# Source-row gathers on the Pool queue: paced in pairs of tiles, with one running completion semaphore in place of one per slot

A Trainium2 kernel in raw Bass, reviewed for correctness before it was run.

## The reference

~~~python
import numpy as np
import jax
import jax.numpy as jnp
def _softmax(x, axis=-1):
    return jax.nn.softmax(x, axis=axis)
def _gelu(x):
    return jax.nn.gelu(x, approximate=True)
def _silu(x):
    return jax.nn.silu(x)
def _sigmoid(x):
    return jax.nn.sigmoid(x)
def _layernorm(x, axis=-1, eps=1e-05):
    m = jnp.mean(x, axis=axis, keepdims=True)
    v = jnp.var(x, axis=axis, keepdims=True)
    return (x - m) / jnp.sqrt(v + eps)
def _scatter_add(tgt, idx, src, axis=0):
    return tgt.at[idx].add(src)
def _segment_sum(src, seg, n):
    return jax.ops.segment_sum(src, seg, n)
kernel_name = 'mk_gnn_resnorm_d1_gnn_r8_304728'
def setup_inputs(seed: int=0):
    np.random.seed(seed)
    _w = jnp.asarray
    def _rec_inputs():
        import jax
        import jax.numpy as jnp
        _gk = jax.random.key(seed)
        x = -0.000202 + 1 * jax.random.normal(jax.random.fold_in(_gk, 1), (12500, 64), jnp.float32)
        src = jax.random.randint(jax.random.fold_in(_gk, 2), (400000,), 0, 12500, jnp.int32)
        dst = jax.random.randint(jax.random.fold_in(_gk, 3), (400000,), 0, 12500, jnp.int32)
        _o = jnp.argsort(dst, stable=True)
        src = src[_o]
        dst = dst[_o]
        edge_attr_16 = 0.000196303 + 1.00016 * jax.random.normal(jax.random.fold_in(_gk, 11), (400000, 16), jnp.float32)
        return (x, src, dst, edge_attr_16)
    x, src, dst, edge_attr_16 = _rec_inputs()
    def _L0_gnn_setup():
        import jax, jax.numpy as jnp
        import numpy as np
        N_NODES = 12500
        N_EDGES = 200000
        HIDDEN = 64
        EDGE_DIM = 16
        key = jax.random.key(seed)
        ks = jax.random.split(key, 9)
        x = jax.random.normal(ks[0], (N_NODES, HIDDEN), dtype=jnp.float32)
        edge_index = jax.random.randint(ks[1], (2, N_EDGES), 0, N_NODES, dtype=jnp.int32)
        edge_attr = jax.random.normal(ks[2], (N_EDGES, EDGE_DIM), dtype=jnp.float32)
        s1 = 1.0 / np.sqrt(HIDDEN * 2 + EDGE_DIM)
        s2 = 1.0 / np.sqrt(HIDDEN)
        s3 = 1.0 / np.sqrt(HIDDEN * 2)
        W1 = jax.random.uniform(ks[3], (HIDDEN * 2 + EDGE_DIM, HIDDEN), jnp.float32, -s1, s1)
        b1 = jax.random.uniform(ks[4], (HIDDEN,), jnp.float32, -s1, s1)
        W2 = jax.random.uniform(ks[5], (HIDDEN, HIDDEN), jnp.float32, -s2, s2)
        b2 = jax.random.uniform(ks[6], (HIDDEN,), jnp.float32, -s2, s2)
        W3 = jax.random.uniform(ks[7], (HIDDEN * 2, HIDDEN), jnp.float32, -s3, s3)
        b3 = jax.random.uniform(ks[8], (HIDDEN,), jnp.float32, -s3, s3)
        return {'x': x, 'edge_index': edge_index, 'edge_attr': edge_attr, 'W1': W1, 'b1': b1, 'W2': W2, 'b2': b2, 'W3': W3, 'b3': b3}
    _L0_gnn_all = _L0_gnn_setup()
    _L0_gnn_in = {k: v for k, v in _L0_gnn_all.items() if k in ('W1', 'b1', 'W2', 'b2', 'W3', 'b3')}
    del _L0_gnn_all
    return {'x': x, 'src': src, 'dst': dst, 'edge_attr_16': edge_attr_16, 'L0_gnn_W1': _L0_gnn_in['W1'], 'L0_gnn_b1': _L0_gnn_in['b1'], 'L0_gnn_W2': _L0_gnn_in['W2'], 'L0_gnn_b2': _L0_gnn_in['b2'], 'L0_gnn_W3': _L0_gnn_in['W3'], 'L0_gnn_b3': _L0_gnn_in['b3']}
def reference(x, src, dst, edge_attr_16, L0_gnn_W1, L0_gnn_b1, L0_gnn_W2, L0_gnn_b2, L0_gnn_W3, L0_gnn_b3):
    import jax
    import jax.numpy as jnp
    def _L0_gnn_ref(x, edge_index, edge_attr, W1, b1, W2, b2, W3, b3):
        import jax, jax.numpy as jnp
        import numpy as np
        N_NODES = 12500
        N_EDGES = 200000
        HIDDEN = 64
        EDGE_DIM = 16
        src, dst = (edge_index[0], edge_index[1])
        m_in = jnp.concatenate([x[src], x[dst], edge_attr], axis=-1)
        h = jax.nn.silu(m_in @ W1 + b1)
        messages = jax.nn.silu(h @ W2 + b2)
        agg = jax.ops.segment_sum(messages, dst, num_segments=x.shape[0])
        node_in = jnp.concatenate([x, agg], axis=-1)
        return jax.nn.silu(node_in @ W3 + b3)
    edge_index = jnp.stack([src, dst])
    x = _layernorm(x + _L0_gnn_ref(x, edge_index, edge_attr_16, L0_gnn_W1, L0_gnn_b1, L0_gnn_W2, L0_gnn_b2, L0_gnn_W3, L0_gnn_b3), axis=-1)
    return x
_drawn_inputs = setup_inputs
def setup_inputs(seed=0):
    import zlib
    import numpy as np
    out = dict(_drawn_inputs(seed))
    spreads = {}
    factors = {}
    for name, (base, spread) in spreads.items():
        noise = np.random.default_rng([zlib.crc32(name.encode()), seed]).standard_normal(out[name].shape)
        drawn = base * np.exp(spread * noise) if base else spread * noise
        out[name] = jnp.asarray(drawn.astype(out[name].dtype))
    for name, factor in factors.items():
        out[name] = (out[name] * factor).astype(out[name].dtype)
    return out
~~~

## The kernel before

This version passed the check below.

Parts that the change does not touch are left out, as marked.

~~~python
import concourse.bass as bass
import concourse.mybir as mybir
from contextlib import ExitStack
def gnn_layer(nc, x, src, dst, edge_attr, W1, b1, W2, b2, W3, b3, out):
    F32, I32, F32R = mybir.dt.float32, mybir.dt.int32, mybir.dt.float32r
    ALU, ACT, AX = mybir.AluOpType, mybir.ActivationFunctionType, mybir.AxisListType
    P = 128
    N, H = x.shape
    E, D = edge_attr.shape
    T = 8
    HT = T // 2
    G = P * T
    FULL = E // G
    TT = (E - FULL * G) // P
    assert 0 < TT < T and E == FULL * G + TT * P and 2 * H == P and T * D == P
    NG = FULL + 1
    WIN = P - H - D
    LASTW = N - WIN
    IOTA = slice(WIN, 2 * WIN)
    OH, XS, EA = slice(0, WIN), slice(WIN, WIN + H), slice(WIN + H, P)
    NT = -(-N // P)
    NPAD = NT * P
    N0 = (NT - 1) * P
    NREM = N - N0
    EPS = 1e-5
    C = HT * P
    B = 24
    BODIES = FULL // B
    S = 12
    CH = 8
    RING = 3
    NW = 6
    LEAD = 3
    CHUNKS = FULL // CH
    assert B % S == 0 and B == CH * RING and B % NW == 0 and FULL - CHUNKS * CH < CH - 1 and FULL > BODIES * B
    LT = B * G * N // (E * P)
    LN = LT * P
    PER_GROUP = LN // B
    LOTS = BODIES - 1
    LAST_T = NT - LOTS * LT
    SETTLED = 4
    LOT_READ, LOT_SUM, LOT_ZC, LOT_SILU, LOT_MEAN, LOT_SQ, LOT_STD, LOT_NORM, LOT_STORE = 8, 9, 10, 11, 12, 13, 14, 15, 17
    assert LN % B == 0 and LAST_T == T and LT < T and SETTLED <= LOT_READ
    QF = FULL // P
    QR = FULL - QF * P
    Q = QF + 1
    PER_BODY = 12
    PICKED = T - 1
    PARTS = 2
    HB = C // H
    ROUNDS = 2
    PLACES = ROUNDS * HB
    SETS = -(-NT // PLACES)
    PLACE_MASK = P * (PLACES - 1)
    PIECES = [(r, c) for r in range(ROUNDS) for c in range(SETS) if c * PLACES + r * HB < NT]
    NP = len(PIECES)
    assert P * PLACES * (1 << (SETS - 1).bit_length()) > NPAD and PER_BODY % 2 == 0
    AFTER_SUMS, AFTER_SECOND, AFTER_FIRST = range(3)
    SPOTS = 3 * B
    def spot(piece):
        return piece * SPOTS // (PER_BODY * NP)
    KEY_MASK = sum(P * PLACES << i for i in range((SETS - 1).bit_length())) + P - 1
    BEGUN = [spot(i * NP) for i in range(PER_BODY)]
    HALF = [spot(i * NP + sum(r == 0 for r, _ in PIECES) - 1) for i in range(PER_BODY)]
    ENDED = [spot(i * NP + NP - 1) for i in range(PER_BODY)]
    KEYED = [min(h + 1, e) for h, e in zip(HALF, ENDED)]
    TARGET = [e // 3 + 3 for e in ENDED]
    assert len(set(t % B for t in TARGET)) == PER_BODY and max(TARGET) < B + S
    FIRST_PICK, BODY_OF = min(TARGET), {t % B: i for i, t in enumerate(TARGET)}
    def picked(g):
        i = BODY_OF.get(g % B)
        return i is not None and 0 <= (g - TARGET[i]) // B < BODIES
    def tiles_of(g):
        return TT if g == FULL else T - picked(g)
    def rows_landed(k, v):
        def upto(g):
            return sum(tiles_of(h) for h in range(g % S, g + 1, S))
        if isinstance(k, int):
            return 16 * upto(k * B + v)
        each = upto(2 * B + v) - upto(B + v)
        assert all(upto(q * B + v) == upto(B + v) + (q - 1) * each for q in range(1, BODIES) if q * B + v < FULL)
        return k * (16 * each) + 16 * (upto(B + v) - each)
    ctx = ExitStack()
    with ctx:
        def sb(name, shape, dt=F32):
            return ctx.enter_context(nc.sbuf_tensor(name, shape, dt))
        def pb(name, banks=()):
            return ctx.enter_context(nc.psum_tensor(name, [P, *banks, C], F32))
        def sem(name):
            return ctx.enter_context(nc.semaphore(name))
        node_d = nc.dram_tensor("node_terms", [NPAD, 2 * H], F32, kind="Internal").ap()
        sums = sb("sums", [P, NPAD])
        parts = sb("parts", [P, PARTS, NT, H], F32R)
        edge_in = sb("edge_in", [P, S, T, P])
        src_i = sb("src_i", [P, RING, CH, T], I32)
        dst_i = sb("dst_i", [P, RING, CH, T], I32)
        ea = sb("ea", [P, RING, CH, T * D])
        dst_g = sums[:, 0:Q * G].bitcast(I32).rearrange("p (q e) -> p q e", e=G)
        xs = sums[:, Q * G:Q * G + NT * H].rearrange("p (k f) -> p k f", f=H)
        at_first, at_last = (sums[:, Q * G + NT * H + i * G:Q * G + NT * H + (i + 1) * G] for i in range(2))
        assert (Q + 2) * G + NT * H <= NPAD
        ident = sb("ident", [P, P])
        iota = sb("iota", [P, P])
        ones = sb("ones", [P, P])
        zero_col = sb("zero_col", [P, 1])
        w_in = sb("w_in", [P, NW, H])
# ... lines 107 to 123 left out
        flags_i = sb("flags_i", [2, 1], I32)
        tail_dst = sb("tail_dst", [P, TT], I32)
        tail_ends = sb("tail_ends", [P, 2, TT])
        ends = sb("ends", [P, Q + 1])
        ends_all = sb("ends_all", [P, 1])
# ... lines 129 to 142 left out
        every = sb("every", [P, H])
        pair = sb("pair", [P, 2, 2, H])
        lot_T = sb("lot_T", [P, LN])
        y = sb("y", [P, T, H])
# ... lines 147 to 158 left out
        s_zeroed = sem("zeroed")
        s_ident = sem("ident_made")
        s_const = sem("iotas_made")
        s_dst_g = sem("dst_g_loaded")
        s_x = sem("x_loaded")
        s_w = sem("weights_loaded")
        s_chk = sem("check_step")
        s_base = sem("base_spread")
        s_out_T = sem("outside_transposed")
        s_flag = sem("general_known")
        s_split = sem("split_step")
        s_xT = sem("x_transposed")
        s_xTc = sem("x_T_copied")
        s_node = sem("node_terms_done")
        s_nodec = sem("node_terms_copied")
        s_noded = [sem("node_terms_stored0"), sem("node_terms_stored1")]
        s_clear = sem("sums_cleared")
        s_src = [sem(f"src_loaded{q}") for q in range(RING)]
        s_dst = [sem(f"dst_loaded{q}") for q in range(RING)]
        s_ea = [sem(f"ea_loaded{q}") for q in range(RING)]
        s_tail = sem("tail_src_loaded")
        s_tail_dst = sem("tail_dst_loaded")
        s_tail_ea = sem("tail_ea_loaded")
        s_win = [sem(f"window_loaded{w}") for w in range(NW)]
        s_xg = [sem(f"x_gathered{s}") for s in range(S)]
        s_eac = sem("ea_placed")
        s_rel = sem("dst_rel_made")
        s_oh = sem("onehot_made")
        s_in_T = sem("edge_in_transposed")
        s_in_c = sem("edge_in_copied")
        s_z1 = sem("z1_done")
        s_h = sem("h_done")
        s_z2 = sem("z2_done")
        s_biased = sem("z2_biased")
        s_msg = sem("messages_done")
        s_cut = sem("tail_cut")
        s_every = sem("tiles_summed")
        s_masked = sem("messages_masked")
        s_other = sem("second_node_summed")
        s_pair = sem("pair_made")
        s_agg = sem("window_summed")
        s_added = sem("window_added")
        s_find = sem("find_step")
        s_diag = sem("key_diag_made")
        s_keys = sem("keys_spread")
        s_rowsT = sem("rows_T_made")
        s_round = sem("round_done")
        s_picked = sem("rows_picked")
        s_row = sem("picked_tile_made")
# ... lines 208 to 233 left out
        ANY = 2
        SRC, DST = 0, 1
        REST = CHUNKS * CH
        src_v = src[0:FULL * G].rearrange("(g p t) -> g p t", p=P, t=T)
        dst_v = dst[0:FULL * G].rearrange("(g p t) -> g p t", p=P, t=T)
        ea_v = edge_attr[0:FULL * G, :].rearrange("(g p t) d -> g p (t d)", p=P, t=T)
        src_c = src[0:REST * G].rearrange("(c g p t) -> c p g t", g=CH, p=P, t=T)
        dst_c = dst[0:REST * G].rearrange("(c g p t) -> c p g t", g=CH, p=P, t=T)
        ea_c = edge_attr[0:REST * G, :].rearrange("(c g p t) d -> c p g (t d)", g=CH, p=P, t=T)
        src_r = src[REST * G:FULL * G].rearrange("(g p t) -> p g t", p=P, t=T)
        dst_r = dst[REST * G:FULL * G].rearrange("(g p t) -> p g t", p=P, t=T)
        ea_r = edge_attr[REST * G:FULL * G, :].rearrange("(g p t) d -> p g (t d)", p=P, t=T)
        src_t = src[FULL * G:E].rearrange("(p t) -> p t", t=TT)
        dst_t = dst[FULL * G:E].rearrange("(p t) -> p t", t=TT)
        ea_t = edge_attr[FULL * G:E, :].rearrange("(p t) d -> p (t d)", t=TT)
        n_weights = 2 * NW + 1 + 4 + 2 + 2 + 2 + 1 + 1
        BANKS = [(k, min(k + HT, NT)) for k in range(0, NT, HT)]
        assert all((b - a) % 2 == 0 for a, b in BANKS)
        staged = [h_T[:, :], lot_T[:, 0:C]]
        node_v = node_d.rearrange("(k p) c -> p k c", p=P)
        def row(w):
            return w.rearrange("(a n) -> a n", a=1)
        def column(w):
            return w.rearrange("(n a) -> n a", a=1)
        msg_all = msg[:, :, :, :].rearrange("p c a f -> p (c a f)")
        def done(k, v):
            return k * B + (v + 1)
        def ring(v):
            return v // CH % RING, v % CH
        def loaded(k, v):
            return k * 16 + 16 * (v // B + 1)
        @block.sync
        def _(sp):
            def load_chunk(c, q):
                sp.dma_start(src_i[:, q, :, :], src_c[c]).then_inc(s_src[q], 16)
                sp.dma_start(dst_i[:, q, :, :], dst_c[c]).then_inc(s_dst[q], 16)
                sp.dma_start(ea[:, q, :, :], ea_c[c]).then_inc(s_ea[q], 16)
            def load_rest(q):
                many = FULL - REST
                sp.dma_start(src_i[:, q, 0:many, :], src_r).then_inc(s_src[q], 16)
                sp.dma_start(dst_i[:, q, 0:many, :], dst_r).then_inc(s_dst[q], 16)
                sp.dma_start(ea[:, q, 0:many, :], ea_r).then_inc(s_ea[q], 16)
                sp.dma_start(src_i[:, q, many, 0:TT], src_t).then_inc(s_tail, 16)
                sp.dma_start(dst_i[:, q, many, 0:TT], dst_t).then_inc(s_tail_dst, 16)
                sp.dma_start(dst_i[:, q, many, TT:T], no_node[:, TT:T]).then_inc(s_tail_dst, 16)
                sp.dma_start(ea[:, q, many, 0:TT * D], ea_t).then_inc(s_tail_ea, 16)
            sp.dma_start(src_i[:, 0, :, :], src_c[0]).then_inc(s_src[0], 16)
            sp.dma_start(dst_g[:, 0:QF, :],
                         dst[0:QF * P * G].rearrange("(q p e) -> p q e", p=P, e=G)).then_inc(s_dst_g, 16)
            sp.wait_ge(s_zeroed, 1)
            sp.dma_start(dst_g[0:QR, QF, :],
                         dst[QF * P * G:FULL * G].rearrange("(p e) -> p e", e=G)).then_inc(s_dst_g, 16)
            sp.dma_start(dst_g[QR:QR + 1, QF, 0:TT * P], row(dst[FULL * G:E])).then_inc(s_dst_g, 16)
            sp.dma_start(dst_g[QR:QR + 1, QF, TT * P:G],
                         row(dst[FULL * G:FULL * G + G - TT * P])).then_inc(s_dst_g, 16)
            sp.dma_start(tail_dst[:, :], dst_t).then_inc(s_dst_g, 16)
            sp.dma_start(xs[:, 0:NT - 1, :],
                         x[0:N0, :].rearrange("(k p) f -> p k f", p=P)).then_inc(s_x, 16)
            sp.dma_start(xs[0:NREM, NT - 1, :], x[N0:N, :]).then_inc(s_x, 16)
            sp.dma_start(src_i[:, 1, :, :], src_c[1]).then_inc(s_src[1], 16)
            sp.dma_start(dst_i[:, 0, :, :], dst_c[0]).then_inc(s_dst[0], 16)
            sp.dma_start(ea[:, 0, :, :], ea_c[0]).then_inc(s_ea[0], 16)
# ... lines 296 to 313 left out
            def store_lot(n, b):
                sp.wait_ge(lots.norm, n + 1)
                sp.dma_start(out[bass.ds(b * LN, LN), :].rearrange("(k p) f -> p k f", p=P), y[:, 0:LT, :]).then_inc(lots.out, 16)
            def body(k, with_lot=True, last=False):
                for u in range(B):
                    if with_lot and u == 0:
                        load_lot(k - 1, k - 1)
                    sp.wait_ge(s_z1, done(k, u))
                    load_window(k * B + (u + NW), u % NW)
                    if u % CH == CH - 1:
                        if not last:
                            load_chunk(k * RING + (RING + u // CH), u // CH)
                        elif u < CH:
                            load_rest(u // CH)
                    if with_lot and u == LOT_STORE:
                        store_lot(k - 1, k - 1)
            def redo(first):
# ... lines 331 to 334 left out
            for n in range(2):
                sp.wait_ge(s_noded[n], 16 * len(BANKS[n::2]))
            with sp.If(general == 0):
                for g in range(NW):
                    load_window(g, g)
                body(0, with_lot=False)
                with sp.Fori(1, BODIES - 1) as k:
                    body(k)
                body(BODIES - 1, last=True)
                for g in range(BODIES * B + NW, NG):
                    sp.wait_ge(s_z1, g - NW + 1)
                    load_window(g, g % NW)
# ... lines 347 to 350 left out
            with sp.Else():
# ... lines 352 to 356 left out
                def load_any(g):
                    sp.dma_start(src_i[:, 0, 0, :], src_v[g]).then_inc(a_load, 16)
                    sp.dma_start(dst_i[:, 0, 0, :], dst_v[g]).then_inc(a_load, 16)
                    sp.dma_start(ea[:, 0, 0, :], ea_v[g]).then_inc(a_load, 16)
                load_any(0)
                with sp.Fori(1, FULL) as g:
                    sp.wait_ge(a_added, g * NT)
                    sp.nop(nofuse=True)
                    load_any(g)
                sp.wait_ge(a_added, FULL * NT)
                sp.dma_start(src_i[:, 0, 0, 0:TT], src_t).then_inc(a_load, 16)
                sp.dma_start(dst_i[:, 0, 0, 0:TT], dst_t).then_inc(a_load, 16)
                sp.dma_start(ea[:, 0, 0, 0:TT * D], ea_t).then_inc(a_load, 16)
                sp.wait_ge(s_sums, 1)
                redo(0)
            first = LOTS * LT
            sp.dma_start(y[:, 0:LAST_T - 1, :], x[first * P:N0, :].rearrange("(k p) f -> p k f", p=P)).then_inc(final.x, 16)
            sp.dma_start(y[0:NREM, LAST_T - 1, :], x[N0:N, :]).then_inc(final.x, 16)
            sp.dma_start(term[:, :, :], node_v[:, first:NT, H:2 * H]).then_inc(final.term, 16)
            sp.wait_ge(final.norm, 1)
            sp.dma_start(out[first * P:N0, :].rearrange("(k p) f -> p k f", p=P), y[:, 0:LAST_T - 1, :]).then_inc(final.out, 16)
            sp.dma_start(out[N0:N, :], y[0:NREM, LAST_T - 1, :]).then_inc(final.out, 16)
            sp.wait_ge(final.out, 32)
        @block.gpsimd
        def _(pool):
            nc.gpsimd.memset(ident[:], 0.0).then_inc(s_ident, 1)
            pool.wait_ge(s_ident, 1)
            nc.gpsimd.affine_select(out=ident[:], in_=ident[:], compare_op=ALU.not_equal, fill=1.0, base=0,
                                    pattern=[[-1, P]], channel_multiplier=1).then_inc(s_ident, 1)
            nc.gpsimd.iota(iota[:], pattern=[[1, P]], base=0, channel_multiplier=0,
                           allow_small_or_imprecise_dtypes=True).then_inc(s_const, 1)
            nc.gpsimd.iota(early[:], pattern=[[P * PER_GROUP, Q]], base=-PER_GROUP * SETTLED, channel_multiplier=PER_GROUP,
                           allow_small_or_imprecise_dtypes=True).then_inc(s_const, 1)
            nc.gpsimd.iota(key_of[:], pattern=[[P * PLACES, SETS]], base=0, channel_multiplier=1,
                           allow_small_or_imprecise_dtypes=True).then_inc(s_const, 1)
            nc.gpsimd.iota(place_of[:], pattern=[[P, PLACES]], base=0, channel_multiplier=0,
                           allow_small_or_imprecise_dtypes=True).then_inc(s_const, 1)
            def gather(indices, to_slot, tiles, arrived):
                for t in range(tiles):
                    pool.indirect_dma_start(
                        out=edge_in[:, to_slot, t, XS], out_offset=None, in_=x[:, :],
                        in_offset=bass.IndirectOffsetOnAxis(ap=indices[:, t:t + 1], axis=0),
                    ).then_inc(arrived, 16)
            def fill(k, v, tiles):
                q, column_of = ring(v)
                if column_of == 0:
                    pool.wait_ge(s_src[q], loaded(k, v))
                    pool.nop(nofuse=True)
                gather(src_i[:, q, column_of, :], v % S, tiles, s_xg[v % S])
            for g in range(S):
                fill(0, g, tiles_of(g))
            pool.wait_ge(s_flag, 1)
            general = pool.value_load(flags_i[0:1, 0:1], min_val=0, max_val=1)
            with pool.If(general == 0):
                def refill(k, v, tiles):
                    pool.wait_ge(s_in_T, done(k, v - S))
                    pool.nop(nofuse=True)
                    fill(k, v, tiles)
                turns = (FULL - S) // B
                with pool.Fori(0, turns) as k:
                    for v in range(S, S + B):
                        refill(k, v, T - ((v % B) in BODY_OF))
                for g in range(S + turns * B, FULL):
                    refill(0, g, tiles_of(g))
                pool.wait_ge(s_in_T, FULL - S + 1)
                pool.wait_ge(s_tail, 16)
                gather(src_i[:, ring(FULL)[0], FULL % CH, :], FULL % S, TT, s_xg[FULL % S])
            with pool.Else():
                def gather_both(tiles):
                    gather(src_i[:, 0, 0, :], SRC, tiles, a_gath[SRC])
                    gather(dst_i[:, 0, 0, :], DST, tiles, a_gath[DST])
                with pool.Fori(0, FULL) as g:
                    pool.wait_ge(a_load, g * 48 + 48)
                    pool.nop(nofuse=True)
                    gather_both(T)
                pool.wait_ge(a_load, FULL * 48 + 48)
                gather_both(TT)
        @block.scalar
        def _(act):
            act.wait_ge(s_zeroed, 2)
            loads = [(w_in[XS, w, :], W1[0:H, :]) for w in range(NW)]
            loads += [(w_in[EA, w, :], W1[2 * H:2 * H + D, :]) for w in range(NW)]
            loads += [(w_dst[XS, :], W1[H:2 * H, :])]
            for a in range(2):
                half = slice(a * H, a * H + H)
                loads += [(w_node[half, a, 0, :], W1[H:2 * H, :]), (w_node[half, a, 1, :], W3[0:H, :]),
                          (w3a[half, :], W3[H:2 * H, :]), (w2_bd[half, half], W2), (b1_col[half, :], column(b1))]
            loads += [(b2_rep[:, :], row(b2).to_broadcast([P, H])), (b_node[:, 1, :], row(b3).to_broadcast([P, H]))]
            assert len(loads) == n_weights
            for to, of in loads:
                act.dma_start(to, of).then_inc(s_w, 16)
            nc.scalar.activation(tables[:, :], zero_col[:, :], ACT.Silu, bias=zero_col[:, :])
            for n, (a, b) in enumerate(BANKS):
# ... lines 450 to 452 left out
                nc.scalar.copy(in_T[:, n % 2, 0:(b - a) * H], in_ps[:, n % 2, 0:(b - a) * H]).then_inc(s_xTc, 1)
            act.wait_ge(s_split, 2 * len(BANKS))
            nc.scalar.copy(sums[:, NPAD // 2:NPAD], zero_col[:, :].to_broadcast([P, NPAD - NPAD // 2])).then_inc(s_clear, 1)
            def place_ea(k, v, tail=False):
                q, column_of = ring(v)
                act.wait_ge(s_ea[q], loaded(k, v))
                if tail:
                    act.wait_ge(s_tail_ea, 16)
                nc.scalar.copy(edge_in[:, v % S, :, EA],
                               ea[:, q, column_of, :].rearrange("p (t d) -> p t d", d=D)).then_inc(s_eac, 1)
            def copy_inputs(k, v):
                act.wait_ge(s_in_T, done(k, v))
# ... lines 465 to 483 left out
            def step(k, u, with_lot=False):
                copy_inputs(k, u + 1)
                if not (isinstance(k, int) and k * B + u + LEAD > FULL):
                    place_ea(k, u + LEAD, tail=isinstance(k, int) and k * B + u + LEAD == FULL)
                second_silu(k, u)
                if with_lot and u == LOT_READ:
                    act.wait_ge(s_added, k * B + SETTLED)
                    read_lot(k - 1, k - 1)
                if with_lot and u == LOT_SILU:
                    update(lots, k - 1, LT)
                if with_lot and u == LOT_STD:
                    deviation(lots, k - 1, LT)
                first_silu(k, u + 1)
# ... lines 497 to 517 left out
            with act.Else():
                def any_group(g, loaded_to, tiles):
                    act.wait_ge(a_load, loaded_to)
                    nc.scalar.copy(edge_in[:, SRC, 0:tiles, EA],
                                   ea[:, 0, 0, 0:tiles * D].rearrange("p (t d) -> p t d", d=D)).then_inc(a_eac, 1)
                    act.wait_ge(a_z1, g + 1)
                    nc.scalar.activation(h_T[:, :], z1_ps[:, :], ACT.Silu, bias=b1_col[:, :]).then_inc(a_h, 1)
# ... lines 525 to 534 left out
        def _(dve):
# ... lines 536 to 591 left out
            for n, (a, b) in enumerate(BANKS):
                first, second = (parts[:, i, a:b, :] for i in range(PARTS))
                nc.vector.tensor_copy(first, xs[:, a:b, :]).then_inc(s_split, 1)
                dve.wait_ge(s_split, n * 2 + 1)
                nc.vector.tensor_sub(second, xs[:, a:b, :], first).then_inc(s_split, 1)
                dve.wait_ge(s_node, n + 1)
                if n >= 2:
                    dve.wait_ge(s_noded[n % 2], 16 * (n // 2))
                nc.vector.tensor_add(staged[n % 2][:, 0:(b - a) * P].rearrange("p (k c) -> p k c", c=P),
                                     pick_ps[n % 2][:, 0:(b - a) * P].rearrange("p (k c) -> p k c", c=P),
                                     b_node[:, :, :].rearrange("p a f -> p (a f)").unsqueeze(1).to_broadcast([P, b - a, P])
                                     ).then_inc(s_nodec, 1)
            dve.wait_ge(s_split, 2 * len(BANKS))
            nc.vector.memset(sums[:, 0:NPAD // 2], 0.0).then_inc(s_clear, 1)
            def window_start(g):
# ... lines 607 to 627 left out
            def pair_messages(k, v, tail=False):
# ... lines 629 to 645 left out
                dve.wait_ge(s_other, done(k, v))
                nc.vector.tensor_sub(pair[:, v % 2, 0, :], every[:, :], pair[:, v % 2, 1, :]).then_inc(s_pair, 1)
            def add_messages(k, v):
                at = window_start(k * B + v)
# ... lines 650 to 725 left out
            def normalise(of, n, m):
# ... lines 727 to 729 left out
                nc.vector.tensor_mul(y[:, 0:m, :], y[:, 0:m, :],
                                     rstd[:, 0:m].unsqueeze(2).to_broadcast([P, m, H])).then_inc(of.norm, 1)
            def step(k, u, first=False, with_picks=True, with_lot=False):
                if with_lot and u == LOT_READ + 1:
                    dve.wait_ge(lots.read, k)
# ... lines 735 to 739 left out
                at = u + LEAD
                if not (isinstance(k, int) and k * B + at > FULL):
                    prepare(k, at, tail=isinstance(k, int) and k * B + at == FULL)
                if with_picks:
                    beside(k, u, AFTER_SECOND)
                if with_lot and u == LOT_ZC:
                    add_term(lots, k - 1, LT)
                if with_lot and u == LOT_MEAN:
                    mean(lots, k - 1, LT, k * 16)
                if with_lot and u == LOT_SQ:
                    squares(lots, k - 1, LT)
                if with_lot and u == LOT_SQ + 1:
                    variance(lots, k - 1, LT)
                if with_lot and u == LOT_NORM:
                    normalise(lots, k - 1, LT)
                pair_messages(k, u)
# ... lines 756 to 764 left out
            with dve.If(general == 0):
# ... lines 766 to 771 left out
                for u in range(B):
                    step(0, u, first=True)
                with dve.Fori(1, BODIES) as k:
                    for u in range(B):
                        step(k, u, with_lot=True)
                for u in range(FULL - BODIES * B):
                    step(BODIES, u, with_picks=False)
                add_messages(0, FULL - 1)
                add_bias(0, FULL)
                pair_messages(0, FULL, tail=True)
                add_messages(0, FULL)
                dve.wait_ge(s_added, NG)
# ... lines 784 to 786 left out
            with dve.Else():
                any_tiles = edge_in[:, ANY, :, :]
                def any_group(g, loaded_to, tiles):
                    if tiles < T:
                        dve.wait_ge(a_rel, FULL * (NT + 1))
                        nc.vector.memset(dst_rel[:, 0, tiles:T], -1.0)
                    dve.wait_ge(a_load, loaded_to)
                    nc.vector.tensor_copy(dst_rel[:, 0, 0:tiles], dst_i[:, 0, 0, 0:tiles]).then_inc(a_rel, 1)
                    for ends in (SRC, DST):
                        dve.wait_ge(a_T, g * 2 + (ends + 1))
                        nc.vector.tensor_copy(in_T[:, 0, :], in_ps[:, 0, :])
                        nc.vector.tensor_copy(in_T[:, 1, :], in_ps[:, 1, :]).then_inc(a_Tc, 1)
                    dve.wait_ge(a_z2, g + 1)
                    bias_z2().then_inc(a_biased, 1)
                    with dve.Fori(0, NT) as k:
                        dve.wait_ge(a_rel, g * (NT + 1) + k + 1)
                        nc.vector.tensor_tensor(
                            any_tiles, iota[:, :].unsqueeze(1).to_broadcast([P, T, P]),
                            dst_rel[:, 0, :].unsqueeze(2).to_broadcast([P, T, P]), ALU.is_equal).then_inc(a_oh, 1)
                        dve.wait_ge(a_oh, g * NT + k + 1)
                        nc.vector.tensor_scalar(dst_rel[:, 0, :], dst_rel[:, 0, :], float(-P), None,
                                                ALU.add).then_inc(a_rel, 1)
                        dve.wait_ge(a_agg, g * NT + k + 1)
                        window = sums[H:P, bass.ds(k * P, P)]
                        nc.vector.tensor_add(window, window, agg_ps[H:P, 0:P]).then_inc(a_added, 1)
                for s in range(S):
                    dve.wait_ge(s_xg[s], 16 * tiles_of(s))
                nc.vector.memset(edge_in[:, SRC:DST + 1, :, :], 0.0).then_inc(a_clear, 1)
                with dve.Fori(0, FULL) as g:
                    any_group(g, g * 48 + 48, T)
                any_group(FULL, FULL * 48 + 48, TT)
                dve.wait_ge(a_added, NG * NT)
                nc.vector.memset(done_mark[:, :], 0.0).then_inc(s_sums, 1)
                redo(0)
            add_term(final, 0, LAST_T)
            mean(final, 0, LAST_T, 32)
            squares(final, 0, LAST_T)
            variance(final, 0, LAST_T)
            normalise(final, 0, LAST_T)
        @block.tensor
        def _(pe):
            pe.wait_ge(s_ident, 2)
            pe.wait_ge(s_chk, 2)
            nc.tensor.matmul(z1_ps[:, 0:Q * P], ones[:, :], base_diag[:, :, :].rearrange("p q c -> p (q c)"),
                             start=True, stop=True).then_inc(s_base, 1)
            pe.wait_ge(s_chk, 9 + 3 * (Q + 1))
            nc.tensor.transpose(z2_ps[0:2, 0:P], outside[:, :], ident[:, :]).then_inc(s_out_T, 1)
            pe.wait_ge(s_x, 16 * 2)
            pe.wait_ge(s_w, 16 * n_weights)
            for n in range(len(BANKS) + 1):
                if n < len(BANKS):
                    a, b = BANKS[n]
                    if n >= 2:
                        pe.wait_ge(s_xTc, n - 1)
                    for j in range((b - a) // 2):
                        last = nc.tensor.transpose(in_ps[:, n % 2, j * P:(j + 1) * P],
                                                   xs[:, a + 2 * j:a + 2 * j + 2, :].rearrange("p k f -> p (k f)"), ident[:, :])
                    last.then_inc(s_xT, 1)
                if n:
                    a, b = BANKS[n - 1]
                    pe.wait_ge(s_xTc, n)
                    if n >= 3:
                        pe.wait_ge(s_nodec, n - 2)
                    for j in range((b - a) // 2):
                        last = nc.tensor.matmul(pick_ps[(n - 1) % 2][:, j * 2 * P:(j + 1) * 2 * P],
                                                in_T[:, (n - 1) % 2, j * P:(j + 1) * P],
                                                w_node[:, :, :, :].rearrange("p a b f -> p (a b f)"), start=True, stop=True)
                    last.then_inc(s_node, 1)
            pe.wait_ge(s_nodec, len(BANKS))
            pe.wait_ge(s_flag, 1)
            def transpose_tiles(s):
                for t in range(T):
                    last = nc.tensor.transpose(in_ps[:, t // HT, t % HT * P:(t % HT + 1) * P],
                                               edge_in[:, s, t, :], ident[:, :])
                return last
            def transpose_inputs(k, v):
                pe.wait_ge(s_oh, done(k, v))
                pe.wait_ge(s_eac, done(k, v))
                pe.wait_ge(s_xg[v % S], rows_landed(k, v))
                i = BODY_OF.get(v % B)
                if i is not None and (not isinstance(k, int) or picked(k * B + v)):
                    pe.wait_ge(s_row, (k + (v - TARGET[i]) // B) * PER_BODY + (i + 1))
                transpose_tiles(v % S).then_inc(s_in_T, 1)
            def first_layer(k, v):
                pe.wait_ge(s_win[v % NW], k * (16 * (B // NW)) + 16 * (v // NW + 1))
                pe.wait_ge(s_in_c, done(k, v))
                nc.tensor.matmul(z1_ps[0:H, :], w_in[:, v % NW, :], in_T[:, 0, :], start=True, stop=True)
                nc.tensor.matmul(z1_ps[H:P, :], w_in[:, v % NW, :], in_T[:, 1, :], start=True, stop=True).then_inc(s_z1, 1)
            def by_edges():
                for c in range(HT):
                    last = nc.tensor.matmul(z2_ps[:, c * P:(c + 1) * P], h_T[:, c * P:(c + 1) * P], w2_bd[:, :],
                                            start=True, stop=True)
                return last
            def second_layer(k, v):
                pe.wait_ge(s_h, done(k, v))
                by_edges().then_inc(s_z2, 1)
            def sum_messages(k, v, tail=False):
                pe.wait_ge(s_pair, done(k, v))
                for i, tile in ((0, 0), (1, TT - 1 if tail else T - 1)):
                    last = nc.tensor.matmul(agg_ps[i * H:(i + 1) * H, OH], pair[:, v % 2, i, :], edge_in[:, v % S, tile, OH],
                                            start=True, stop=True)
                last.then_inc(s_agg, 1)
            def spread_keys(k, i):
                n = k * PER_BODY + i
                if not (isinstance(k, int) and n == 0):
                    pe.wait_ge(s_picked, n * ROUNDS - 1)
                pe.wait_ge(s_diag, n + 1)
                nc.tensor.matmul(pick_ps[0][:, 0:P], ones[:, :], key_diag[:, :], start=True, stop=True).then_inc(s_keys, 1)
            def pick_piece(k, i, piece):
                n = k * PER_BODY + i
# ... lines 897 to 899 left out
                if piece == 0:
                    pe.wait_ge(s_rowsT, n + 1)
                done_with = (r, c + 1) not in PIECES
                for j in range(PARTS):
                    last = nc.tensor.matmul(pick_ps[r][:, 0:(b - a) * H], rows_T[:, i % 2, c, :],
                                            parts[:, j, a:b, :].rearrange("p k f -> p (k f)"),
                                            start=(c == 0 and j == 0), stop=(done_with and j == PARTS - 1))
                if done_with:
                    last.then_inc(s_round, 1)
# ... lines 909 to 917 left out
            def update(of, n, m, lot):
                for t in range(m):
                    last = nc.tensor.matmul(upd_ps[:, t * H:(t + 1) * H], lot[:, t * P:(t + 1) * P], w3a[:, :],
                                            start=True, stop=True)
                last.then_inc(of.z3, 1)
            def step(k, u, first=False, with_picks=True, with_lot=False):
                transpose_inputs(k, u + 1)
                if not (first and u == 0):
                    sum_messages(k, u - 1)
                if with_picks:
                    beside(k, u, AFTER_SUMS)
                second_layer(k, u)
                if with_picks:
                    beside(k, u, AFTER_SECOND)
                if with_lot and u == LOT_SUM:
                    pe.wait_ge(lots.read, k)
                    update(lots, k - 1, LT, lot_T)
# ... lines 935 to 986 left out
_INS = ["x", "src", "dst", "edge_attr_16", "L0_gnn_W1", "L0_gnn_b1", "L0_gnn_W2", "L0_gnn_b2", "L0_gnn_W3", "L0_gnn_b3"]
def kernel(**inputs):
# ... lines 989 to 994 left out
    for name in _INS:
        a = _np.ascontiguousarray(inputs[name])
        arrays[f"in_{name}_dram"] = a
        args.append(nc.dram_tensor(f"in_{name}_dram", a.shape, _mybir.dt.from_np(a.dtype), kind="ExternalInput").ap())
    out = nc.dram_tensor("out_0_dram", inputs["x"].shape, _mybir.dt.float32, kind="ExternalOutput").ap()
# ... lines 1000 to 1003 left out
~~~

## The change

The gathers of `x[src]` used one semaphore for each of the twelve `edge_in` slots and were issued as fast as slots came free. This version issues each group's tiles in pairs and holds the second tile of a pair until the previous pair has landed, so only a few gathers are in flight at once. Tiles 0 to 5 count on three pair semaphores, and the last pair counts on a single `s_xg` that runs through all groups. TensorE then waits only for the cumulative count of last-pair tiles, which `rows_landed` now computes.

~~~diff
--- before.py
+++ after.py
@@ -71,16 +71,21 @@
         i = BODY_OF.get(g % B)
         return i is not None and 0 <= (g - TARGET[i]) // B < BODIES
     def tiles_of(g):
         return TT if g == FULL else T - picked(g)
-    def rows_landed(k, v):
+    PAIRS = T // 2
+    LAST_PAIR = T - 2
+    def last_of(g):
+        return tiles_of(g) if g == FULL else tiles_of(g) - LAST_PAIR
+    def rows_landed(k, v, bodies=range(1, BODIES)):
         def upto(g):
-            return sum(tiles_of(h) for h in range(g % S, g + 1, S))
+            return sum(last_of(h) for h in range(g + 1))
         if isinstance(k, int):
             return 16 * upto(k * B + v)
-        each = upto(2 * B + v) - upto(B + v)
-        assert all(upto(q * B + v) == upto(B + v) + (q - 1) * each for q in range(1, BODIES) if q * B + v < FULL)
-        return k * (16 * each) + 16 * (upto(B + v) - each)
+        one, two, *_ = bodies
+        each = upto(two * B + v) - upto(one * B + v)
+        assert all(upto(q * B + v) == upto(one * B + v) + (q - one) * each for q in bodies if q * B + v < FULL)
+        return k * (16 * each) + 16 * (upto(one * B + v) - one * each)
     ctx = ExitStack()
     with ctx:
         def sb(name, shape, dt=F32):
             return ctx.enter_context(nc.sbuf_tensor(name, shape, dt))
@@ -179,9 +184,10 @@
         s_tail = sem("tail_src_loaded")
         s_tail_dst = sem("tail_dst_loaded")
         s_tail_ea = sem("tail_ea_loaded")
         s_win = [sem(f"window_loaded{w}") for w in range(NW)]
-        s_xg = [sem(f"x_gathered{s}") for s in range(S)]
+        s_pair_of_x = [sem(f"x_pair_gathered{j}") for j in range(PAIRS - 1)]
+        s_xg = sem("x_gathered")
         s_eac = sem("ea_placed")
         s_rel = sem("dst_rel_made")
         s_oh = sem("onehot_made")
         s_in_T = sem("edge_in_transposed")
@@ -390,20 +396,31 @@
             nc.gpsimd.iota(key_of[:], pattern=[[P * PLACES, SETS]], base=0, channel_multiplier=1,
                            allow_small_or_imprecise_dtypes=True).then_inc(s_const, 1)
             nc.gpsimd.iota(place_of[:], pattern=[[P, PLACES]], base=0, channel_multiplier=0,
                            allow_small_or_imprecise_dtypes=True).then_inc(s_const, 1)
-            def gather(indices, to_slot, tiles, arrived):
-                for t in range(tiles):
+            def gather_tile(indices, to_slot, t, arrived):
                     pool.indirect_dma_start(
                         out=edge_in[:, to_slot, t, XS], out_offset=None, in_=x[:, :],
                         in_offset=bass.IndirectOffsetOnAxis(ap=indices[:, t:t + 1], axis=0),
                     ).then_inc(arrived, 16)
+            def gather(indices, to_slot, tiles, arrived):
+                for t in range(tiles):
+                    gather_tile(indices, to_slot, t, arrived)
+            TURNS = range((FULL - S) // B)
             def fill(k, v, tiles):
                 q, column_of = ring(v)
                 if column_of == 0:
                     pool.wait_ge(s_src[q], loaded(k, v))
                     pool.nop(nofuse=True)
-                gather(src_i[:, q, column_of, :], v % S, tiles, s_xg[v % S])
+                for t in range(tiles):
+                    pair, second = t // 2, t % 2
+                    if second and pair:
+                        pool.wait_ge(s_pair_of_x[pair - 1], k * (32 * B) + 32 * (v + 1))
+                        pool.nop(nofuse=True)
+                    elif second and not (isinstance(k, int) and k * B + v == 0):
+                        pool.wait_ge(s_xg, rows_landed(k, v - 1, TURNS))
+                        pool.nop(nofuse=True)
+                    gather_tile(src_i[:, q, column_of, :], v % S, t, s_xg if t >= LAST_PAIR else s_pair_of_x[pair])
             for g in range(S):
                 fill(0, g, tiles_of(g))
             pool.wait_ge(s_flag, 1)
             general = pool.value_load(flags_i[0:1, 0:1], min_val=0, max_val=1)
@@ -411,17 +428,17 @@
                 def refill(k, v, tiles):
                     pool.wait_ge(s_in_T, done(k, v - S))
                     pool.nop(nofuse=True)
                     fill(k, v, tiles)
-                turns = (FULL - S) // B
+                turns = len(TURNS)
                 with pool.Fori(0, turns) as k:
                     for v in range(S, S + B):
                         refill(k, v, T - ((v % B) in BODY_OF))
                 for g in range(S + turns * B, FULL):
                     refill(0, g, tiles_of(g))
                 pool.wait_ge(s_in_T, FULL - S + 1)
                 pool.wait_ge(s_tail, 16)
-                gather(src_i[:, ring(FULL)[0], FULL % CH, :], FULL % S, TT, s_xg[FULL % S])
+                gather(src_i[:, ring(FULL)[0], FULL % CH, :], FULL % S, TT, s_xg)
             with pool.Else():
                 def gather_both(tiles):
                     gather(src_i[:, 0, 0, :], SRC, tiles, a_gath[SRC])
                     gather(dst_i[:, 0, 0, :], DST, tiles, a_gath[DST])
@@ -808,10 +825,9 @@
                                                 ALU.add).then_inc(a_rel, 1)
                         dve.wait_ge(a_agg, g * NT + k + 1)
                         window = sums[H:P, bass.ds(k * P, P)]
                         nc.vector.tensor_add(window, window, agg_ps[H:P, 0:P]).then_inc(a_added, 1)
-                for s in range(S):
-                    dve.wait_ge(s_xg[s], 16 * tiles_of(s))
+                dve.wait_ge(s_xg, rows_landed(0, S - 1))
                 nc.vector.memset(edge_in[:, SRC:DST + 1, :, :], 0.0).then_inc(a_clear, 1)
                 with dve.Fori(0, FULL) as g:
                     any_group(g, g * 48 + 48, T)
                 any_group(FULL, FULL * 48 + 48, TT)
@@ -861,9 +877,9 @@
                 return last
             def transpose_inputs(k, v):
                 pe.wait_ge(s_oh, done(k, v))
                 pe.wait_ge(s_eac, done(k, v))
-                pe.wait_ge(s_xg[v % S], rows_landed(k, v))
+                pe.wait_ge(s_xg, rows_landed(k, v))
                 i = BODY_OF.get(v % B)
                 if i is not None and (not isinstance(k, int) or picked(k * B + v)):
                     pe.wait_ge(s_row, (k + (v - TARGET[i]) // B) * PER_BODY + (i + 1))
                 transpose_tiles(v % S).then_inc(s_in_T, 1)
~~~

## The check

The check is the build for the chip, then a run in the instruction-level simulator with its race detector on. The run must end, and the outputs must be finite and agree with the reference within bounds. The ways it can end:

A. it passes
B. a data race: two accesses to the same memory (SBUF, PSUM or DRAM) that nothing orders, a PSUM bank conflict among them
C. a semaphore race: a wait that different increments can meet, or an increment or clear that is not ordered with a wait and can change what the wait sees
D. deadlock or hang: instructions wait on each other for ever, whether the build finds the cycle, the simulator stops, or the run times out
E. NaN or inf turns up in an output or on the way
F. wrong values: finite, but they differ from the reference by more than the check allows
G. a read of memory that was never written or still holds another tile's data, or an access out of bounds
H. the build refuses the kernel: no space, an operand or instruction that the hardware rules do not allow, or a check of the builder such as low-precision accumulation
I. the chip stops the program with an error

## The review, before the run

Constants: FULL=390, TT=5, B=24, S=12, BODIES=16, PAIRS=4, LAST_PAIR=6. TARGET is 4, 6, …, 26, so every even group from 4 to 386 is picked and gathers seven tiles. All other full groups gather eight.

**Does `s_xg` cover tiles 0–5?** TensorE's only wait for gathered rows is `pe.wait_ge(s_xg, rows_landed(k, v))`, after which `transpose_tiles` reads all eight tiles.
- Eight tiles: t=3 waits for pair 0, t=5 for pair 1, t=7 for pair 2. Tile 7 counts on `s_xg`, so the full count implies that tiles 0–5 landed.
- Seven tiles: the waits sit under `if second and pair`, and tile 6 is not a second tile. Tiles 4 and 5 go out on `s_pair_of_x[2]`, then tile 6 goes out on `s_xg` with no wait on pair 2.
- Group 4: `rows_landed(0, 4)` = 16·(2+2+2+2+1) = 144, reached when tile 6 lands. The first wait covering group 4's tiles 4 and 5 is Pool's at t=7 of group 5, `s_pair_of_x[2]` ≥ 192. TensorE never observes it before transposing group 4.
- `s_oh`, `s_eac` and `s_row` concern other columns or tile 7. Nothing explicit orders the writes of `edge_in[:, 4, 4:6, XS]` before the transposes. This repeats in all 192 picked groups. The old per-slot count included all seven tiles.

What could save it is queue order. The Trainium skill's "DMA: Bandwidth & Descriptors" says DMAs through one queue are not ordered and names the completion semaphore as the author's ordering. It also says software-generated DMAs post strongly ordered increments from all 16 engines, so silicon may be kinder. A detector that orders same-queue DMAs would stay silent.

**Tail on `s_xg`.** The five tail gathers also count on `s_xg`. Before them Pool waits only for `s_in_T` ≥ 379 and `s_tail`. Tiles 6 and 7 of group 389 may still be in flight, because no wait for `rows_landed(0, 389)` precedes the tail. TensorE's wait for group 389 can then be met partly by tail increments. The old code used slot 6's own semaphore. This is a second hole, of the semaphore kind, but it comes at the end of the run.

**Checked and found safe**
- `s_xg` between full groups: t=1 waits for the previous group's total, so the next last pair cannot raise the count early.
- Pair 0 and pair 1 waits, 32·(g+1), equal everything issued so far. Pair 2 after a seven-tile group is waited at the next odd group with all four DMAs counted.
- Pool's loop: turns=15, g=12..371, and all its even groups are picked. Each body adds 36 last-pair tiles, so the `TURNS` assertion holds for v−1=11..34.
- TensorE's form (bodies 1..15, v up to 24, g up to 384) is linear too. Integer cases use `upto` directly, and the tail adds 5.
- Slot reuse: `refill` still waits for `s_in_T` of v−S. Group g+1's t=7 orders leftover pair 2 writes before the slot is refilled.
- General branch: `rows_landed(0, 11)` = 320. Group 11 has eight tiles, and its t=7 wait covers group 10's pair 2, so the memset is safe.
- Deadlock: the new Pool waits depend only on gathers already issued. The prefill needs nothing from TensorE.
- Counts peak at 12480 on a pair semaphore and 9488 on `s_xg`. The general branch already uses larger values.
- Shapes, dtypes, indices and arithmetic are unchanged. The deeper indent in `gather_tile` is valid Python.

Least trusted: tile 6 of a seven-tile group, issued with no wait on `s_pair_of_x[2]`. If the detector follows semaphores alone, the transpose of tiles 4 and 5 is reported well before the tail is reached.

A 26%, B 50%, C 17%, D 2%, E 1%, F 1%, G 2%, H 1%, I 0%

Forecast: B.

## The result

The version failed with a semaphore race.

~~~text
SemaphoreRace: PE (I-9788) waits for semaphore $139 x_gathered >= 9408, which can be met by Pool (I-3572) (incremented it to 9392), Pool (I-3577) (incremented it to 9408) and also by Pool (I-3591) (incremented it to 9472), Pool (I-3594) (incremented it to 9488): on hardware the wait may pass after either.
~~~

## The repair

A later version passed the same check. Against the failing version:

~~~diff
--- before.py
+++ after.py
@@ -431,18 +431,19 @@
                     fill(k, v, tiles)
                 turns = len(TURNS)
                 with pool.Fori(0, turns) as k:
                     for v in range(S, S + B):
                         refill(k, v, T - ((v % B) in BODY_OF))
                 for g in range(S + turns * B, FULL):
                     refill(0, g, tiles_of(g))
                 pool.wait_ge(s_in_T, FULL - S + 1)
                 pool.wait_ge(s_tail, 16)
+                pool.wait_ge(s_xg, rows_landed(0, FULL - 1))
                 gather(src_i[:, ring(FULL)[0], FULL % CH, :], FULL % S, TT, s_xg)
             with pool.Else():
                 def gather_both(tiles):
                     gather(src_i[:, 0, 0, :], SRC, tiles, a_gath[SRC])
                     gather(dst_i[:, 0, 0, :], DST, tiles, a_gath[DST])
                 with pool.Fori(0, FULL) as g:
                     pool.wait_ge(a_load, g * 48 + 48)
                     pool.nop(nofuse=True)
                     gather_both(T)
~~~

## Why

**The fault.** `s_xg` now runs through all groups, and the five tail gathers count on it too: `gather(src_i[:, ring(FULL)[0], FULL % CH, :], FULL % S, TT, s_xg)`. Nothing makes Pool wait for the last full group's count before it issues them.

**The numbers.** With FULL = 390 there are 390 full groups. Of these, 192 are picked (the even groups 4 to 386) and put one tile on `s_xg`. The other 198 put two. `rows_landed(0, 389)` is 16·(192 + 2·198) = 9408, the value in the message. The totals rise with every group, so the wait `pe.wait_ge(s_xg, rows_landed(k, v))` for 9408 belongs to group 389 alone. By the running count, the increments to 9392 and 9408 are that group's tiles 6 and 7. The tail adds 80, from 9424 to 9488. The named increments to 9472 and 9488 are its last two.

**The order of events.**
- At tile 1 of group 389, Pool waits for `s_xg` ≥ `rows_landed(0, 388)` = 9376. Then it issues tiles 6 and 7.
- At tile 7 it waits only on `s_pair_of_x[2]`.
- Before the tail it waits for `s_in_T` ≥ 379 and `s_tail` ≥ 16. Neither says that tiles 6 and 7 have landed.
- Seven gathers on one semaphore can therefore be in flight together. Tail increments can fill the count that TensorE takes for tiles 6 and 7.

Between full groups this cannot happen, because `fill` holds tile 1 with `pool.wait_ge(s_xg, rows_landed(k, v - 1, TURNS))`. The tail goes through plain `gather`, which has no such wait.

In the kernel before, the tail counted on `s_xg[FULL % S]`, slot 6. The previous group on that slot is 378. `pool.wait_ge(s_in_T, FULL - S + 1)` already put the tail after TensorE's wait for group 378. With one shared semaphore, that line guards the reuse of the slot but no longer the count.

**The repair.** One line does it: `pool.wait_ge(s_xg, rows_landed(0, FULL - 1))` before the tail. All the increments issued by then sum to exactly 9408, so Pool passes only when every one has arrived. A tail increment can then come only after the value is already 9408, so it cannot help to meet TensorE's wait. This is a cure, since it adds the missing order. It cannot deadlock, as it depends only on gathers already issued.

**What has nothing to do with it.** The pair semaphores, the slopes in `rows_landed` and the seven-tile groups are the same in the version that passed. In those groups tile 6 is still issued without a wait for tiles 4 and 5, and the check accepts it.

**Not settled.** The message does not show why it names only the tail's last two increments. The runs do not show whether the checker accepts the seven-tile path through queue order, through the ordering of the increments or for another reason. No stale read was shown.

## On a chip

The fault could do harm on a chip: the Trainium skill's "DMA: Bandwidth & Descriptors" says that a DMA's sixteen increments arrive engine by engine, and that with two DMAs in flight on one semaphore the later one's early increments can fill the earlier one's count, with stale partitions observed on trn2 in one test program. Here TensorE could transpose old rows in tiles 6 or 7 of group 389. This rests on that page and the code; no chip run of this kernel is shown.

## The review in hindsight

The review named the cause but chose another letter. Under "Tail on `s_xg`" it wrote that "TensorE's wait for group 389 can then be met partly by tail increments", which is the tool's message. It gave C 17% and B 50%.

The sentence "Nothing explicit orders the writes of `edge_in[:, 4, 4:6, XS]` before the transposes." is true of the semaphore waits. The step that went wrong was to give B half the weight on it. That needed a detector that follows semaphores alone, while the review's own next paragraph held the counter-argument. On the software-generated path all 16 engines post a strongly ordered increment. By the page cited there, the 16 counts of tile 6 therefore follow each engine's earlier writes for tiles 4 and 5, though the runs do not show that the checker accepts the path for this reason. The repaired version keeps that path and passes.

The two places differ in kind, and that could have been seen before any run, though not how the checker treats the first. In the seven-tile case the wait needs every engine's last increment. In the tail case increments of different gathers can replace each other in one sum, and no queue order prevents that. Putting the tail second because "it comes at the end of the run" only held if the first suspicion was one that the check reports.

## What to carry to other kernels

When per-slot semaphores are merged into one running count, list every site that increments the new one, the epilogue included. For each, find the wait that holds it back until the previous total has arrived. A wait that guards the reuse of a buffer may also have guarded its semaphore, and that second duty can be lost in the merge. For DMAs, queue order does not replace this wait, because different engines' increments of two transfers can add up to the same value.
